# A change to a kernel

A Trainium2 kernel in Tile. Each change is traced through the code before it is run; then its result is given, and at the end why.

## The reference

~~~python
import numpy as np
import jax
import jax.numpy as jnp
def _softmax(x, axis=-1):
    return jax.nn.softmax(x, axis=axis)
def _gelu(x):
    return jax.nn.gelu(x, approximate=True)
def _silu(x):
    return jax.nn.silu(x)
def _sigmoid(x):
    return jax.nn.sigmoid(x)
def _layernorm(x, axis=-1, eps=1e-5):
    m = jnp.mean(x, axis=axis, keepdims=True)
    v = jnp.var(x, axis=axis, keepdims=True)
    return (x - m) / jnp.sqrt(v + eps)
def _scatter_add(tgt, idx, src, axis=0):
    return tgt.at[idx].add(src)
def _segment_sum(src, seg, n):
    return jax.ops.segment_sum(src, seg, n)
kernel_name = 'mk_adj_preln_d1_adj_256_ff77d3'
def setup_inputs(seed: int = 0):
    np.random.seed(seed)
    _w = jnp.asarray
    def _rec_inputs():
        import jax
        import jax.numpy as jnp
        _gk = jax.random.key(seed)
        x = 7.22e-05 + 1 * jax.random.normal(jax.random.fold_in(_gk, 1), (64, 256, 256), jnp.float32)
        _a = jax.random.bernoulli(jax.random.fold_in(_gk, 2), 0.0625, (64, 256, 256))
        _a = jnp.logical_or(_a, jnp.swapaxes(_a, -1, -2))
        _a = jnp.logical_or(_a, jnp.eye(256, dtype=bool))
        _af = _a.astype(jnp.float32)
        adj = _af
        return x, adj
    x, adj = _rec_inputs()
    def _L0_gnn_setup():
        import jax, jax.numpy as jnp
        import numpy as np
        from jax import lax
        DIM = 256
        EPS = 1e-05
        def _bn(h, g, b, m, v):
            scale = g / jnp.sqrt(v + EPS)
            return h * scale[None, :, None] + (b - m * scale)[None, :, None]
        def _conv1d(h, w, pad):
            return lax.conv_general_dilated(h, w, window_strides=(1,), padding=[(pad, pad)], dimension_numbers=('NCH', 'OIH', 'NCH'))
        key = jax.random.key(seed)
        ks = jax.random.split(key, 16)
        bs, n, d = (16, 2048, DIM)
        s = 0.05
        return {'x': jax.random.normal(ks[0], (bs, n, d), jnp.float32), 'mask': jnp.ones((bs, n, n), jnp.float32), 'w_se': jax.random.normal(ks[1], (3, d), jnp.float32) * s, 'b_se': jnp.zeros((3,), jnp.float32), 'conv1_w': jax.random.normal(ks[2], (d, d, 1), jnp.float32) * s, 'bn1_g': jnp.ones((d,), jnp.float32), 'bn1_b': jnp.zeros((d,), jnp.float32), 'bn1_m': jnp.zeros((d,), jnp.float32), 'bn1_v': jnp.ones((d,), jnp.float32), 'conv2_w': jax.random.normal(ks[3], (d, d, 17), jnp.float32) * s, 'bn2_g': jnp.ones((d,), jnp.float32), 'bn2_b': jnp.zeros((d,), jnp.float32), 'bn2_m': jnp.zeros((d,), jnp.float32), 'bn2_v': jnp.ones((d,), jnp.float32), 'w_msg': jax.random.normal(ks[4], (d, d), jnp.float32) * s, 'b_msg': jnp.zeros((d,), jnp.float32), 'w_ih': jax.random.normal(ks[5], (3 * d, 2 * d), jnp.float32) * s, 'b_ih': jnp.zeros((3 * d,), jnp.float32), 'w_hh': jax.random.normal(ks[6], (3 * d, d), jnp.float32) * s, 'b_hh': jnp.zeros((3 * d,), jnp.float32)}
    _L0_gnn_all = _L0_gnn_setup()
    _L0_gnn_in = {k: v for k, v in _L0_gnn_all.items() if k in ('w_se', 'b_se', 'conv1_w', 'bn1_g', 'bn1_b', 'bn1_m', 'bn1_v', 'conv2_w', 'bn2_g', 'bn2_b', 'bn2_m', 'bn2_v', 'w_msg', 'b_msg', 'w_ih', 'b_ih', 'w_hh', 'b_hh', )}
    del _L0_gnn_all
    return {
        "x": x,
        "adj": adj,
        "L0_gnn_w_se": _L0_gnn_in["w_se"],
        "L0_gnn_b_se": _L0_gnn_in["b_se"],
        "L0_gnn_conv1_w": _L0_gnn_in["conv1_w"],
        "L0_gnn_bn1_g": _L0_gnn_in["bn1_g"],
        "L0_gnn_bn1_b": _L0_gnn_in["bn1_b"],
        "L0_gnn_bn1_m": _L0_gnn_in["bn1_m"],
        "L0_gnn_bn1_v": _L0_gnn_in["bn1_v"],
        "L0_gnn_conv2_w": _L0_gnn_in["conv2_w"],
        "L0_gnn_bn2_g": _L0_gnn_in["bn2_g"],
        "L0_gnn_bn2_b": _L0_gnn_in["bn2_b"],
        "L0_gnn_bn2_m": _L0_gnn_in["bn2_m"],
        "L0_gnn_bn2_v": _L0_gnn_in["bn2_v"],
        "L0_gnn_w_msg": _L0_gnn_in["w_msg"],
        "L0_gnn_b_msg": _L0_gnn_in["b_msg"],
        "L0_gnn_w_ih": _L0_gnn_in["w_ih"],
        "L0_gnn_b_ih": _L0_gnn_in["b_ih"],
        "L0_gnn_w_hh": _L0_gnn_in["w_hh"],
        "L0_gnn_b_hh": _L0_gnn_in["b_hh"],
    }
def reference(x, adj, L0_gnn_w_se, L0_gnn_b_se, L0_gnn_conv1_w, L0_gnn_bn1_g, L0_gnn_bn1_b, L0_gnn_bn1_m, L0_gnn_bn1_v, L0_gnn_conv2_w, L0_gnn_bn2_g, L0_gnn_bn2_b, L0_gnn_bn2_m, L0_gnn_bn2_v, L0_gnn_w_msg, L0_gnn_b_msg, L0_gnn_w_ih, L0_gnn_b_ih, L0_gnn_w_hh, L0_gnn_b_hh):
    import jax
    import jax.numpy as jnp
    def _L0_gnn_ref(x, mask, w_se, b_se, conv1_w, bn1_g, bn1_b, bn1_m, bn1_v, conv2_w, bn2_g, bn2_b, bn2_m, bn2_v, w_msg, b_msg, w_ih, b_ih, w_hh, b_hh):
        import jax, jax.numpy as jnp
        import numpy as np
        from jax import lax
        DIM = 256
        EPS = 1e-05
        def _bn(h, g, b, m, v):
            scale = g / jnp.sqrt(v + EPS)
            return h * scale[None, :, None] + (b - m * scale)[None, :, None]
        def _conv1d(h, w, pad):
            return lax.conv_general_dilated(h, w, window_strides=(1,), padding=[(pad, pad)], dimension_numbers=('NCH', 'OIH', 'NCH'))
        d = x.shape[-1]
        xc = jnp.transpose(x, (0, 2, 1))
        h = _bn(_conv1d(xc, conv1_w, 0), bn1_g, bn1_b, bn1_m, bn1_v)
        h = jax.nn.relu(h)
        h = _bn(_conv1d(h, conv2_w, 8), bn2_g, bn2_b, bn2_m, bn2_v)
        x_conv = jnp.transpose(jax.nn.relu(h + xc), (0, 2, 1))
        s = x @ w_se.T + b_se
        sq = jnp.sum(s * s, axis=-1)
        dist = sq[:, :, None] + sq[:, None, :] - 2.0 * jnp.einsum('bnd,bmd->bnm', s, s)
        A = jnp.exp(-dist) * mask
        msg = jax.nn.relu(x @ w_msg.T + b_msg)
        x_nmp = jnp.einsum('bnm,bmd->bnd', A, msg)
        x_in = jnp.concatenate([x_conv, x_nmp], axis=-1)
        gi = x_in @ w_ih.T + b_ih
        gh = x @ w_hh.T + b_hh
        gi_r, gi_z, gi_n = (gi[..., :d], gi[..., d:2 * d], gi[..., 2 * d:])
        gh_r, gh_z, gh_n = (gh[..., :d], gh[..., d:2 * d], gh[..., 2 * d:])
        r = jax.nn.sigmoid(gi_r + gh_r)
        z = jax.nn.sigmoid(gi_z + gh_z)
        nn_ = jnp.tanh(gi_n + r * gh_n)
        return (1.0 - z) * nn_ + z * x
    h = jnp.maximum(_layernorm(x, axis=-1), 0.0)
    x = x + _L0_gnn_ref(h, adj, L0_gnn_w_se, L0_gnn_b_se, L0_gnn_conv1_w, L0_gnn_bn1_g, L0_gnn_bn1_b, L0_gnn_bn1_m, L0_gnn_bn1_v, L0_gnn_conv2_w, L0_gnn_bn2_g, L0_gnn_bn2_b, L0_gnn_bn2_m, L0_gnn_bn2_v, L0_gnn_w_msg, L0_gnn_b_msg, L0_gnn_w_ih, L0_gnn_b_ih, L0_gnn_w_hh, L0_gnn_b_hh)
    return x
~~~

## The kernel

This version passes the check below. Parts that the changes do not touch are left out, as marked.

~~~python
from collections import deque
from contextlib import ExitStack
import cmath
import math
import numpy as np
import concourse.bass as bass
import concourse.tile as tile
from concourse import mybir
from concourse.masks import make_identity
from concourse._compat import with_exitstack
FP = mybir.dt.float32
U16 = mybir.dt.uint16
AF = mybir.ActivationFunctionType
ALU = mybir.AluOpType
LN_EPS = 1e-5
BN_EPS = 1e-5
R2 = math.sqrt(0.5)
C8, T8 = math.cos(math.pi / 8), math.tan(math.pi / 8)
C16, T16 = math.cos(math.pi / 16), math.tan(math.pi / 16)
C5, T5 = math.cos(5 * math.pi / 16), math.tan(5 * math.pi / 16)
class Slots:
    def __init__(self, t, A, n, E):
        self.t = t.rearrange("p (a c n e) -> p a c n e", a=A, c=2, n=n)
    def among(self, a, b):
        s = Slots.__new__(Slots)
        s.t = self.t[:, a:b]
        return s
    def __call__(self, c, s, n=1, step=1):
        if c is None:
            v = self.t.rearrange("p a c n e -> p (a c) n e")
        else:
            v = self.t[:, :, c]
        return v[:, :, s:s + step * (n - 1) + 1:step, :]
class Fft:
    def __init__(self, vector, scalar):
        self.v, self.a = vector, scalar
    def stt(self, out, x, s, y):
        self.v.scalar_tensor_tensor(out, x, s, y, op0=ALU.mult, op1=ALU.add)
    def add(self, out, x, y):
        self.v.tensor_add(out, x, y)
    def sub(self, out, x, y):
        self.v.tensor_sub(out, x, y)
    def scale(self, x, s):
        self.a.mul(x, x, s)
    def odd(self, V, T, S):
        q = [self.sub(T(None, 0, 2), V(None, 6, 2), V(None, 2, 2)),
             self.add(T(None, 2, 2), V(None, 6, 2), V(None, 2, 2)),
             self.stt(V(None, 6, 2), T(None, 0, 2), -R2, V(None, 4, 2)),
             self.stt(V(None, 2, 2), T(None, 2, 2), -R2, V(None, 0, 2)),
             self.stt(V(None, 4, 2), T(None, 0, 2), R2, V(None, 4, 2)),
             self.stt(V(None, 0, 2), T(None, 2, 2), R2, V(None, 0, 2))]
        for h in (0, 2):
            q += [self.stt(T(None, h), V(None, h + 1), -T8, V(None, h + 5)),
                  self.stt(T(None, h + 1), V(None, h + 5), T8, V(None, h + 1))]
        for h in (0, 2):
            re, im, s = (T(None, h), T(None, h + 1), 1) if h == 0 else (T(None, h + 1), T(None, h), -1)
            q += [self.stt(V(None, h + 5), re, -s * C8, V(None, h + 4)),
                  self.stt(V(None, h + 1), im, -C8, V(None, h)),
                  self.stt(V(None, h + 4), re, s * C8, V(None, h + 4)),
                  self.stt(V(None, h), im, C8, V(None, h))]
        for h, t in ((0, T16), (2, T5)):
            q += [self.stt(T(0, h, 2), V(1, h, 2), -t, V(1, h + 4, 2)),
                  self.stt(T(1, h, 2), V(1, h + 4, 2), t, V(1, h, 2))]
        for h in range(4):
            c = C16 if h < 2 else C5
            re, im, s = (T(0, h), T(1, h), 1) if h % 2 == 0 else (T(1, h), T(0, h), -1)
            q += [self.stt(V(1, h + 4), re, -s * c, V(0, h + 4)),
                  self.stt(V(1, h), im, -c, V(0, h)),
                  self.stt(V(0, h + 4), re, s * c, V(0, h + 4)),
                  self.stt(V(0, h), im, c, V(0, h))]
        return q + [self.add(S(None, 0, 4), V(None, 4, 4), V(None, 0, 4))]
    def even(self, U, PT, T):
        return [self.add(PT(None, 0, 4), U(None, 4, 4), U(None, 0, 4)),
                self.sub(U(None, 0, 4), U(None, 4, 4), U(None, 0, 4)),
                self.add(T(None, 0, 2), PT(None, 0, 2), PT(None, 2, 2)),
                self.sub(PT(None, 2, 2), PT(None, 0, 2), PT(None, 2, 2)),
                self.sub(T(None, 2), U(None, 1), U(None, 3)),
                self.add(T(None, 3), U(None, 1), U(None, 3)),
                self.add(PT(None, 0), T(None, 0), T(None, 1)),
                self.sub(PT(None, 1), T(None, 0), T(None, 1)),
                self.stt(U(None, 1), T(None, 2), -R2, U(None, 0)),
                self.stt(U(None, 3), T(None, 3), -R2, U(None, 2)),
                self.stt(U(None, 0), T(None, 2), R2, U(None, 0)),
                self.stt(U(None, 2), T(None, 3), R2, U(None, 2)),
                self.sub(T(0, 0), PT(1, 2), PT(1, 3)),
                self.add(T(0, 1), PT(1, 2), PT(1, 3)),
                self.stt(T(1, 0, 2), U(1, 2, 2), -T8, U(1, 0, 2)),
                self.stt(T(1, 2, 2), U(1, 0, 2), T8, U(1, 2, 2)),
                self.stt(PT(1, 2), T(0, 0), -R2, PT(0, 2)),
                self.stt(PT(1, 3), T(0, 1), -R2, PT(0, 3)),
                self.stt(PT(0, 2), T(0, 0), R2, PT(0, 2)),
                self.stt(PT(0, 3), T(0, 1), R2, PT(0, 3)),
                self.stt(U(1, 0), T(1, 0), -C8, U(0, 0)),
                self.stt(U(1, 2), T(1, 2), -C8, U(0, 2)),
                self.stt(U(1, 1), T(1, 3), C8, U(0, 1)),
                self.stt(U(1, 3), T(1, 1), -C8, U(0, 3)),
                self.stt(U(0, 0), T(1, 0), C8, U(0, 0)),
                self.stt(U(0, 2), T(1, 2), C8, U(0, 2)),
                self.stt(U(0, 1), T(1, 3), -C8, U(0, 1)),
                self.stt(U(0, 3), T(1, 1), C8, U(0, 3)),
                self.add(U(1, 7), PT(0, 0), PT(1, 0)),
                self.sub(PT(1, 0), PT(0, 0), PT(1, 0)),
                self.add(U(None, 6), PT(None, 2), PT(None, 3)),
                self.add(U(0, 7), PT(0, 1), PT(1, 1)),
                self.add(U(None, 4, 2), U(None, 0, 2), U(None, 2, 2))]
    def branch_back(self, Y, T, h):
        t = T5 if h else T16
        b = h // 2
        d = (lambda c, s, n=1: T(c, s, n))
        q = [self.sub(d(0, 0, 2), Y(0, h, 2), Y(1, h, 2)),
             self.sub(d(0, 2, 2), Y(0, h + 4, 2), Y(1, h + 4, 2)),
             self.add(Y(0, h, 2), Y(0, h, 2), Y(1, h, 2)),
             self.add(Y(0, h + 4, 2), Y(0, h + 4, 2), Y(1, h + 4, 2)),
             self.stt(Y(1, h, 2), d(0, 2, 2), t, d(0, 0, 2)),
             self.stt(Y(1, h + 4, 2), d(0, 0, 2), -t, d(0, 2, 2))]
        q += [self.sub(T(0, 0, 2), Y(0, h, 2, 4), Y(0, h + 1, 2, 4)),
              self.sub(T(1, 0), Y(1, h), Y(1, h + 5)),
              self.add(T(1, 1), Y(1, h + 4), Y(1, h + 1)),
              self.add(Y(0, h, 2, 4), Y(0, h, 2, 4), Y(0, h + 1, 2, 4)),
              self.add(Y(1, h), Y(1, h), Y(1, h + 5)),
              self.sub(Y(1, h + 4), Y(1, h + 4), Y(1, h + 1)),
              self.stt(Y(None, h + 1), T(None, 1), T8, T(None, 0)),
              self.stt(Y(None, h + 5), T(None, 0), -T8, T(None, 1))]
        return q
    def odd_back(self, Y, T):
        q = []
        for c, ro in ((0, 1.0), (1, C5 / C16)):
            q += [self.stt(T(c, 0), Y(c, 2), -ro, Y(c, 0)),
                  self.stt(T(c, 2), Y(c, 6), -ro, Y(c, 4)),
                  self.stt(T(c, 1), Y(c, 7), -ro, Y(c, 1)),
                  self.stt(T(c, 3), Y(c, 3), ro, Y(c, 5)),
                  self.stt(Y(c, 0), Y(c, 2), ro, Y(c, 0)),
                  self.stt(Y(c, 4), Y(c, 6), ro, Y(c, 4)),
                  self.stt(Y(c, 1), Y(c, 7), ro, Y(c, 1)),
                  self.stt(Y(c, 5), Y(c, 3), -ro, Y(c, 5))]
        q += [self.add(Y(None, 2, 2), T(None, 0, 2), T(None, 2, 2)),
              self.sub(Y(None, 6, 2), T(None, 2, 2), T(None, 0, 2))]
        return q
    def odd_factors(self, Y):
        return [self.scale(Y(c, s, 2, 4), f) for c, s, f in (
            (0, 1, C8), (1, 0, C16), (1, 1, C16 * C8), (0, 2, R2), (0, 3, R2 * C8), (1, 2, R2 * C16),
            (1, 3, R2 * C16 * C8))]
# ... lines 143 to 156 left out
    def q_factors(self, Y):
        return [self.scale(Y(c, s, 2, 2), f) for c, s, f in ((0, 1, R2), (1, 0, C8), (1, 1, R2 * C8))]
    def p_back(self, Y, T):
        return [self.sub(T(0, 0), Y(1, 4), Y(0, 4)),
# ... lines 161 to 171 left out
                self.sub(Y(0, 6, 2), T(0, 0, 2), Y(0, 6, 2))]
    def join(self, Yu, Yv, T, part):
        yu, yv, t = (lambda s, v=v: v(None, s, 4).rearrange("p (o g) n e -> p o g (n e)", o=2)[:, :, part]
                     for v in (Yu, Yv, T))
        return [self.add(t(0), yu(4), yu(0)),
                self.sub(yu(4), yu(4), yu(0)),
                self.sub(yv(0), t(0), yv(0)),
                self.sub(yv(4), yu(4), yv(4))]
WIDTH = {FP: 4, U16: 2}
class Task:
    __slots__ = ("engine", "call", "cost", "size", "preds", "succs", "late", "first", "begin", "done")
    def __init__(self, engine, call, cost, size, first):
        self.engine, self.call, self.cost, self.size, self.first = engine, call, cost, size, first
        self.preds, self.succs, self.late = set(), [], math.inf
class Proxy:
    def __init__(self, rec, name):
        self.rec, self.name = rec, name
    def __getattr__(self, op):
        return lambda *args, **kw: self.rec.record(self.name, op, args, kw)
class Recorder:
    LANES = 8
    TURN = 1.9
    CALM = 20.0
    LAG = {"tensor": 0.25, "vector": 0.14, "scalar": 0.16, "gpsimd": 0.2, "sync": 0.0}
    OWN = {"tensor": 0.0, "vector": 0.12, "scalar": 0.12, "gpsimd": 0.1, "sync": 0.0}
    def __init__(self, nc):
        self.nc, self.tasks, self.live, self.masks = nc, [], {}, {}
        self.first, self.planned, self.dma = None, 0, 2.3
        self.lanes = [deque([0.0] * self.LANES) for _ in range(2)]
        self.free = dict.fromkeys(self.LAG, 0.0)
        self.last, self.behind = {}, None
        for name in ("tensor", "vector", "scalar", "gpsimd", "sync"):
            setattr(self, name, Proxy(self, name))
# ... lines 205 to 233 left out
    def run(self, ap):
        n = WIDTH[ap.dtype]
        for step, count in reversed(list(ap.ap)):
            if step * WIDTH[ap.dtype] != n and count > 1:
                break
            n *= count
        return n
    def share(self, *aps):
        dims = [next((n for _, n in ap.ap if n > 1), 1) for ap in aps]
        return max(k for k in range(1, 17) if all(n % k == 0 for n in dims))
# ... lines 244 to 246 left out
        m, keep = self.mask(ap), []
# ... lines 248 to 264 left out
        size = 0
# ... lines 266 to 304 left out
    def lag(self, u, v):
        return 0.0 if u.size else (self.OWN if u.engine == v.engine else self.LAG)[u.engine]
    def cost(self, t):
        return 3.2 + t.size if t.size else t.cost
    def plan(self, fixed=False):
# ... lines 310 to 327 left out
        def enable(k):
            at = max((T[p].done + self.lag(T[p], T[k]) for p in T[k].preds), default=0.0)
            ready[T[k].engine].append((at, k))
# ... lines 331 to 336 left out
        def when(e, at, t):
            now = max(free[e], at)
            if t.size:
                now = max(now, self.lanes[e == "gpsimd"][0])
                if e != "gpsimd" and self.pace + self.CALM < t.late < math.inf:
                    now = max(now, self.dma - 1.0)
            return now
# ... lines 344 to 377 left out
        return order
    def emit(self, fixed=False):
        for k in self.plan(fixed):
            self.tasks[k].call()
ROOTS = [cmath.exp(1j * math.pi * (f + 8 * h + 16 * c) / 16) for f in (1, 5) for c in (0, 1) for h in (0, 1)]
ROOTS += [cmath.exp(1j * math.pi * (f + 8 * c) / 8) for c in (0, 1) for f in (1, 5)]
ROOTS += [cmath.exp(1j * math.pi * (1 + 4 * c) / 4) for c in (0, 1)] + [1j]
def filter_points(bins, taps):
    cols = []
    for n in bins:
        z = [(ROOTS[n] if n < 15 else 1.0) ** (taps - 1 - t) for t in range(taps)]
        if n < 15:
            cols += [[v.real for v in z], [v.imag - v.real for v in z], [-v.real - v.imag for v in z]]
        else:
            cols += [[1.0] * taps, [(-1.0) ** (taps - 1 - t) for t in range(taps)]]
    return np.array(cols, np.float64).T
# ... lines 394 to 412 left out
):
    nc = Recorder(tc.nc)
    P = 128
    B, N, D = x.shape
    G = 2
    GB = 8
    PB = GB // G
    NB = B // GB
    NP = B // G
    DC = D // P
    MC = N // P
    W = G * N
    TAPS = c2_wT.shape[1]
    SE = se_wT.shape[1]
    KD = 3 * SE
    Q = 32
    L = 16
    NW = N // L
    BINS = 16
    assert DC == 2 and MC == 2 and W == 512 and B % GB == 0 and KD <= Q
    assert TAPS == L + 1 and NW == 16
    const = ctx.enter_context(tc.tile_pool(name="const", bufs=1))
    psum = ctx.enter_context(tc.tile_pool(name="psum", bufs=1, space=bass.MemoryType.PSUM))
    dram = ctx.enter_context(tc.tile_pool(name="dram", bufs=1, space=bass.MemoryType.DRAM))
    ctx.enter_context(tc.nc.allow_non_contiguous_dma(reason="vectors with channels on partitions"))
    ctx.enter_context(tc.manual_schedule())
    class Ring:
        def __init__(self, tiles):
            self.tiles, self.n = list(tiles), -1
        def __call__(self):
            self.n += 1
            return self.tiles[self.n % len(self.tiles)]
    def keep(name, *dims):
        return const.tile([P, *dims], FP, name=name)
    SL = GB * DC * L * NW
    Ut, Vt = (keep(n, SL) for n in ("U", "V"))
    PTt, Svt, Tt = (keep(n, SL // 2) for n in ("PT", "Sv", "T"))
    fft = Fft(nc.vector, nc.scalar)
    ident = keep("ident", P)
    make_identity(tc.nc, ident)
    neg_half = keep("neg_half", G * MC)
    nc.gpsimd.memset(neg_half, -0.5)
    w_ih = keep("w_ih", 2 * DC, 3 * D)
    w_hh = keep("w_hh", DC, 3 * D)
    w_c1 = keep("w_c1", DC, D)
    w_msg = keep("w_msg", DC, D + SE)
    b_msg = keep("b_msg", D + SE)
    Z = keep("z", 2, G * MC, Q)
    ZT = keep("zT", (1 + MC) * P)
    h1 = keep("h1", G * DC, L, NW + 2)
    x_rows, adj_rows = keep("x", G * MC, D), keep("adj", G * MC, N)
    e_tile, msg_tile = keep("e", G, MC, N), keep("msg", G, MC, D + SE)
    hts = Ring(keep(f"hT{k}", DC, W) for k in range(6))
    st, mv, rstd, shift = (Ring(keep(f"{name}{k}", *dims) for k in range(2)) for name, dims in (
        ("st", (G * MC, 6)), ("mv", (G * MC, 2)), ("rstd", (G * MC,)), ("shift", (G * MC,))))
    SLOTS = 9
    WARM = 24
    slots = [keep(f"wb{k}", DC, D) for k in range(SLOTS)]
    aux = Ring(psum.tile([P, W], FP, name=f"aux{k}") for k in range(4))
    acc = Ring(psum.tile([P, 2, W], FP, name=f"acc{k}") for k in range(2))
    stage_ctx = ExitStack()
    stage = stage_ctx.enter_context(tc.tile_pool(name="stage", bufs=1))
    adjh = keep("adjh", 2 * MC * W // 2).bitcast(U16).rearrange("p (k w) -> p k w", w=W)
    IN = ("h", "xc", "xn")
    U, V = (Slots(t, GB * DC, L // 2, NW) for t in (Ut, Vt))
    PT, Sv, T = (Slots(t, GB * DC, L // 4, NW) for t in (PTt, Svt, Tt))
    Yu = V
    def rows(t, g):
        return t[g].rearrange("(b h c) d -> h b (c d)", h=L // 2, c=MC)
    def row_tile(t, g):
        return t[:, g * MC:(g + 1) * MC, :].rearrange("p c d -> p (c d)")
    def graph(t, g):
        return t[:, g * N:(g + 1) * N]
    def chunk(t, g, c):
        return t[:, g * N + c * P:g * N + (c + 1) * P]
    SPARE = {k + 1: t[:, SL // 4:] for k, t in enumerate((Tt, Svt, PTt))}
    X, ADJ, HT, XNM, STATS = {}, {}, {}, {}, {}
    def load_rows(t, src, i, eng, rows=rows):
        for g in range(G):
            eng.dma_start(out=row_tile(t, g), in_=rows(src, G * i + g))
    def blocks(t, g):
        return t[g].rearrange("(b h c) d -> b h (c d)", h=L // 2, c=MC)
    def load_x(i, eng=nc.sync):
        if i >= NP:
            return
        X[i] = SPARE[i].rearrange("p (q d) -> p q d", d=D) if i in SPARE else x_rows
        load_rows(X[i], x, i, eng, blocks if i <= PB else rows)
    BY_DMA = 4
    ADJD = {}
    def turn_adj(i):
        if i >= NP:
            return
        nc.sync.dma_start_transpose(out=halves, in_=adj[G * i:G * (i + 1)].rearrange("g n m -> (g n) m").bitcast(U16))
        ADJD[i] = halves_d()
        nc.sync.dma_start(out=ADJD[i].rearrange("k p n -> p k n"), in_=halves)
    def load_adj(i, eng=nc.gpsimd):
        if i >= NP:
            return
        if i < BY_DMA:
            load_rows(adj_rows, adj, i, eng)
            return
        for q in range(2 * MC):
            v = ADJD[i].rearrange("k (a h q) n -> q h (k a) n", a=2 * MC, h=L // 2)
            nc.sync.dma_start(out=adjh[:, q], in_=v[q])
    def join_adj(i):
        if not BY_DMA <= i < NP:
            return
        v = adj_rows.bitcast(U16).rearrange("p (g c) (n j) -> p j c g n", g=G, j=2)
        u = adjh.rearrange("p (c j) (g n) -> p j c g n", j=2, g=G)
        for j in range(2):
            nc.scalar.copy(v[:, j], u[:, j])
    halves_d = Ring(dram.tile([2 * MC, P, W], U16, name=f"halves_d{k}") for k in range(6))
    KG = P // TAPS
    NG = -(-P // KG)
    FULL = NG - 1
    MAIN = KG * TAPS // 16 * 16
    PARTS = [(0, FULL // 6), (FULL // 6, FULL // 3), (FULL // 3, FULL)]
    PASSES = [range(0, 6), range(6, 12), range(12, 16)]
    taps = stage.tile([KG * TAPS, NG, DC, D], FP, name="taps")
    evicted = Ring(stage.tile([P, W], FP, name=f"fo{k}") for k in range(8))
    bank_points = [filter_points(p, TAPS) for p in PASSES]
    points = [stage.tile([P, KG * f.shape[1]], FP, name=f"points{n}") for n, f in enumerate(bank_points)]
    def load_taps(dc, a, b, eng):
        v = c2_wT[dc * P + a * KG:dc * P + b * KG].rearrange("(g k) t o -> (k t) g o", k=KG)
        eng.dma_start(out=taps[:MAIN, a:b, dc, :], in_=v[:MAIN])
    def load_last_taps(dc, eng):
        v = c2_wT[dc * P:dc * P + FULL * KG].rearrange("(g k) t o -> (k t) g o", k=KG)
        eng.dma_start(out=taps[MAIN:KG * TAPS, :FULL, dc, :], in_=v[MAIN:])
    def load_last_group(dc, eng):
        last = c2_wT[dc * P + FULL * KG:(dc + 1) * P]
        eng.dma_start(out=taps[:last.shape[0] * TAPS, FULL, dc, :], in_=last.rearrange("k t o -> (k t) o"))
    def load_points(n, eng):
        f = bank_points[n]
        m = np.zeros((P, KG, f.shape[1]), np.float32)
        for k in range(KG):
            m[k * TAPS:(k + 1) * TAPS, k] = f
        eng.dma_start(out=points[n], in_=tc.nc.inline_tensor(m.reshape(P, -1), name=f"points{n}").ap())
    ROWS = {}
    def load_vectors(name, srcs, eng):
        n = [v.shape[0] // P for v in srcs]
        t = const.tile([sum(n), P], FP, name=f"{name}_rows")
        for j, v in enumerate(srcs):
            a = sum(n[:j])
            eng.dma_start(out=t[a:a + n[j]], in_=v.rearrange("(k p) -> k p", p=P))
        ROWS[name] = t, n
    nc.first = 0
    nc.gpsimd.memset(e_tile[:, 0], 0.0)
    load_vectors("bn1", bn1, nc.gpsimd)
    load_vectors("bn2", bn2 + [ih_b, hh_b], nc.gpsimd)
    nc.scalar.dma_start(out=w_c1, in_=c1_wT.rearrange("(k p) o -> p k o", p=P))
    for j in range(PB):
        load_x(j)
    load_points(0, nc.scalar)
    for dc, eng in ((0, nc.sync), (1, nc.scalar)):
        load_taps(dc, *PARTS[0], eng)
        load_last_taps(dc, eng)
    for n in range(1, len(PASSES)):
        load_points(n, nc.scalar)
    for part in PARTS[1:]:
        load_taps(0, *part, nc.sync)
        load_taps(1, *part, nc.scalar)
    load_last_group(0, nc.sync)
    load_last_group(1, nc.scalar)
    nc.first = None
    nc.gpsimd.memset(Z, 0.0)
    nc.gpsimd.memset(Z[:, 0, :, 2 * SE:KD], 1.0)
    nc.gpsimd.memset(Z[:, 1:, :, SE:2 * SE], 1.0)
    nc.gpsimd.memset(h1, 0.0)
    nc.scalar.activation(keep("unused", 1), neg_half[:, :1], AF.Relu)
    mm, transpose = nc.tensor.matmul, (lambda p, v: nc.tensor.transpose(p, v, ident))
    p = aux()
    for _ in range(WARM):
        mm(p[:, :P], e_tile[:, 0, 0, :P], e_tile[:, 0, 0, :P], start=True, stop=True)
    def columns(name):
        t, n = ROWS[name]
        k = sum(n)
        p = aux()
        nc.tensor.transpose(p[:, :k], t, ident[:k, :k])
        c = keep(f"{name}_columns", k)
        nc.vector.tensor_copy(c, p[:, :k])
        return [c[:, sum(n[:j]):sum(n[:j + 1])] for j in range(len(n))]
    def stats(i):
        if i >= NP:
# ... lines 596 to 606 left out
    def norm(i):
        stats(i)
        for j in range(G * MC):
            nc.vector.tensor_scalar(X[i][:, j, :], X[i][:, j, :], STATS[i][1][:, j, 0:1], STATS[i][2][:, j:j + 1],
                                    ALU.subtract, ALU.mult)
    def fold_bn(params, name, factor=1.0):
        g, b, m, v = params
        scale, shift = keep(f"{name}_scale", DC), keep(f"{name}_shift", DC)
        nc.vector.tensor_scalar(scale, v, BN_EPS, None, ALU.add)
        nc.gpsimd.tensor_tensor(scale, scale, neg_half[:, :DC], ALU.pow)
        nc.vector.tensor_mul(scale, scale, g)
        nc.vector.tensor_mul(shift, m, scale)
        nc.vector.tensor_sub(shift, b, shift)
        if factor != 1.0:
            nc.vector.tensor_scalar(scale, scale, factor, None, ALU.mult)
        return scale, shift
    def transpose_h(i):
        HT[i] = hts()
        for dc in range(DC):
            p = aux()
            for j in range(G * MC):
                transpose(chunk(p, j // MC, j % MC), X[i][:, j, dc * P:(dc + 1) * P])
            t = HT[i][:, dc, :].rearrange("p (q h b) -> p q h b", h=L // 2, b=NW)
            u = p.rearrange("p (q b h) -> p q h b", h=L // 2, b=NW)
            if i == 0:
# ... lines 632 to 634 left out
    HP = P // 2
    def turn_h(i):
        if i >= NP:
            return
        h = hh.bitcast(FP).rearrange("p k (q d) -> p k q d", d=HP)
        for q in range(G * MC):
            nc.scalar.activation(h[:, :, q], X[i][:, q, :].rearrange("p (k d) -> p k d", d=HP), AF.Relu,
                                 scale=STATS[i][2][:, q:q + 1], bias=STATS[i][3][:, q:q + 1])
        nc.sync.dma_start_transpose(out=halves.rearrange("p k (q n) -> p (k q) n", n=P),
                                    in_=hh.bitcast(FP).rearrange("p k d -> p (k d)").bitcast(U16))
        load_x(i + 1)
    def sort_h(i):
        if i >= NP:
            return
        for j in range(2):
            for k in range(2):
                nc.sync.dma_start(out=hh[k * HP:(k + 1) * HP, j::2, :], in_=halves[j::2, k::2, :])
    def join_h(i):
        if i >= NP:
            return
        HT[i] = hts()
        v = HT[i].bitcast(U16).rearrange("p c (n j) -> p j c n", j=2)
        u = hh.rearrange("p (c j) n -> p j c n", j=2)
        for j in range(2):
            nc.scalar.copy(v[:, j], u[:, j])
    def conv1(i, both=None):
# ... lines 661 to 663 left out
        qs = [p[:, o] if both else aux() for o in range(DC)]
        for o, q in enumerate(qs):
            for k in range(DC):
                mm(q, w_c1[:, k, o * P:(o + 1) * P], HT[i][:, k, :], start=(k == 0), stop=(k == DC - 1))
        for o, q in enumerate(qs):
            v = h1.rearrange("p (g o) s b -> p o g s b", o=DC)[:, o, :, :, 1:1 + NW]
            u = q.rearrange("p (g s b) -> p g s b", g=G, b=NW)
            if i == 0:
                nc.vector.tensor_scalar(v, u, s1[:, o:o + 1], h1_shift[:, o:o + 1], ALU.mult, ALU.add)
# ... lines 673 to 675 left out
    def split(i):
        if i >= NP:
            return
        j = i % PB
        hv = h1.rearrange("p a (c h) b -> p (a c) h b", c=2)
        A = slice(2 * G * j * DC, 2 * G * (j + 1) * DC)
        for s, b in ((4, 0), (0, 1)):
            a, bb = hv[:, :, s:s + 4, b:b + NW], hv[:, :, s:s + 4, b + 1:b + 1 + NW]
            fft.sub(V(None, s, 4)[:, A], a, bb)
            fft.add(U(None, s, 4)[:, A], a, bb)
    def forward(k, kinds=(0, 1)):
        a = GB * DC // 2
        u, v, pt, sv, t = (s.among(k * a, (k + 1) * a) for s in (U, V, PT, Sv, T))
        if 0 in kinds:
            fft.odd(v, t, sv)
        if 1 in kinds:
            fft.even(u, pt, t)
    filt = [dram.tile([P, f.shape[1], DC, D], FP, name=f"filt{n}") for n, f in enumerate(bank_points)]
    def filters(p, m, g, eng):
        kinds = filt[m].shape[1]
        size = min(KG, P - g * KG)
        for dc in range(DC):
            mm(p[:size * kinds, dc * D:(dc + 1) * D], points[m][:size * TAPS, :size * kinds],
               taps[:size * TAPS, g, dc, :], start=dc == 0, stop=True, skip_group_check=True)
        t = evicted()
        nc.scalar.copy(t[:size * kinds], p[:size * kinds])
        eng.dma_start(
            out=filt[m][g * KG:g * KG + size].rearrange("k t c o -> (k t) (c o)"), in_=t[:size * kinds])
    free = deque(range(SLOTS))
    WB = deque()
    TURNS = []
    for m in range(0, BINS // 2, 2):
        TURNS += [(n, 0) for n in range(2 * m, 2 * m + 4)]
        for n in range(2 * m, 2 * m + 4, 2):
            TURNS += [(k, kind) for kind in (1, 2) for k in (n, n + 1) if (k, kind) != (BINS - 1, 2)]
    pending = deque()
    def load_kinds(count=SLOTS):
        for _ in range(count):
            if not (free and pending):
                return
            n, kind = pending.popleft()
            WB.append((free.popleft(), n, kind))
            m = n // len(PASSES[0])
            nc.sync.dma_start(out=slots[WB[-1][0]], in_=filt[m][:, 3 * (n - PASSES[m][0]) + kind])
    def operands(n):
        if n < 8:
            c, h = n // 2 % 2, n // 4 * 2 + n % 2
            return Sv(c, h), V(c, 4 + h), V(c, h)
        if n < 12:
            c, h = (n - 8) // 2, n % 2
            return U(c, 4 + h), U(c, h), U(c, 2 + h)
        if n < 14:
            return U(n - 12, 6), PT(n - 12, 2), PT(n - 12, 3)
        if n == 14:
            return U(0, 7), PT(0, 1), PT(1, 1)
        return U(1, 7), PT(1, 0), None
    OPEN = {}
    def product(p, n, kind, start):
        k, a, b = WB.popleft()
        assert (a, b) == (n, kind)
        for o in range(DC):
            for c in range(DC):
                mm(p[:, (n % 2 * DC + o) * P:(n % 2 * DC + o + 1) * P], slots[k][:, c, o * P:(o + 1) * P],
                   operands(n)[kind][:, c::DC, 0, :], start=start and not (o or c), stop=c == DC - 1,
                   skip_group_check=True)
        free.append(k)
        load_kinds(2)
    def begin(m):
        p = OPEN[m] = acc()
        for n in (2 * m, 2 * m + 1):
            product(p[:, 0], n, 0, n % 2 == 0)
        nc.scalar.copy(p[:, 1], p[:, 0])
    def complete(m):
        p = OPEN.pop(m)
        for kind in (1, 2):
            for n in (2 * m, 2 * m + 1):
                if operands(n)[kind] is not None:
                    product(p[:, 2 - kind], n, kind, False)
        re, im = (p[:, c].rearrange("p (n a e) -> p a n e", n=2, e=NW) for c in range(2))
        if m < 4:
            nc.scalar.copy(Yv(m % 2, m // 2 * 2, 2), re)
            nc.scalar.copy(Yv(m % 2, 4 + m // 2 * 2, 2), im)
        elif m < 6:
            nc.scalar.copy(Yu(m - 4, 0, 2), re)
# ... lines 760 to 769 left out
    def xcv(j, o):
        return Yvt[:, (o * GB + G * j) * N:(o * GB + G * (j + 1)) * N]
    def join(i):
        j = i % PB
        fft.join(Yu, Yv, T, slice(2 * G * j, 2 * G * (j + 1)))
        for o in range(DC):
            v = xcv(j, o)
            nc.vector.scalar_tensor_tensor(v, v, s2[:, o:o + 1], HT[i][:, o, :], op0=ALU.mult, op1=ALU.add)
            nc.scalar.activation(v, v, AF.Relu, bias=h2_shift[:, o:o + 1])
    def message(i):
        if i >= NP:
            return
        for g in range(G):
            for c in range(MC):
                p = aux()
                for k in range(DC):
                    mm(p[:, :D + SE], chunk(HT[i][:, k], g, c), w_msg[:, k, :], start=(k == 0), stop=(k == DC - 1))
                nc.vector.tensor_add(msg_tile[:, g, c], p[:, :D + SE], b_msg)
        s = msg_tile[:, :, :, D:]
        flat = s.rearrange("p g c s -> p (g c) s")
        nc.scalar.mul(Z[:, 0, :, :SE], flat, -2.0)
        nc.scalar.activation(Z[:, 0, :, SE:2 * SE], flat, AF.Square)
        nc.scalar.copy(Z[:, 1, :, :SE], flat)
        nc.scalar.activation(Z[:, 1, :, 2 * SE:KD], flat, AF.Square)
        for g in range(G):
            nc.scalar.activation(msg_tile[:, g, :, :D], msg_tile[:, g, :, :D], AF.Relu)
# ... lines 796 to 806 left out
    def affinity(i):
        if i >= NP:
            return
        for g in range(G):
            for c in range(MC):
                q = g * MC + c
                p = aux()
                rows_q = slice(q * Q, q * Q + KD)
                mm(p[:, :N], ZT[rows_q, :P], ZT[rows_q, P:], start=True, stop=True)
                nc.scalar.activation(e_tile[:, g, c], p[:, :N], AF.Exp, scale=-1.0)
        for g in range(G):
            for c in range(MC):
                e = e_tile[:, g, c].rearrange("p (c h b) -> p c h b", c=MC, b=NW)
                nc.vector.tensor_mul(e, e, adj_rows[:, g * MC + c].rearrange("p (b h c) -> p c h b", c=MC, b=NW))
        if i < BY_DMA:
            at = adjh.bitcast(FP).rearrange("p a n -> p (a n)").rearrange("p (g c n) -> p g c n", g=G, c=MC)
            for g in range(G):
                q = aux()
                for c in range(MC):
                    for r in range(MC):
                        transpose(q[:, c * N + r * P:c * N + (r + 1) * P], e_tile[:, g, r, c * P:(c + 1) * P])
                nc.scalar.copy(at[:, g].rearrange("p c n -> p (c n)"), q)
        if i + 1 < BY_DMA:
            load_adj(i + 1)
    def aggregate(i):
        if i >= NP:
            return
        XNM[i] = xnms()
        at = e_tile
        if i < BY_DMA:
            at = adjh.bitcast(FP).rearrange("p a n -> p (a n)").rearrange("p (g c n) -> p g c n", g=G, c=MC)
        for dc in range(DC):
            p = aux()
            for g in range(G):
                for c in range(MC):
                    mm(graph(p, g), msg_tile[:, g, c, dc * P:(dc + 1) * P], at[:, g, c, :],
                       start=(c == 0), stop=(c == MC - 1))
            nc.scalar.activation(XNM[i][:, dc, :], p, AF.Copy)
    SUM, ROLE = {}, {}
    def block(i, name, c, g):
        if name == "h":
            return HT[i][:, c, g * N:(g + 1) * N]
        if name == "xn":
            return XNM[i][:, c, g * N:(g + 1) * N]
        o = (c * GB + G * (i % PB) + g) * N
        return Yvt[:, o:o + N]
    def roles():
        if len(free) == SLOTS:
            ROLE.clear()
            for r in ("ah", "axn", "axc", "bh", "bxn", "bxc", "e", "tz0", "tz1"):
                ROLE[r] = free.popleft()
    def give(*names):
        for r in names:
            free.append(ROLE.pop(r))
    def two(t):
        return t.rearrange("p c d -> p (c d)").rearrange("p (j n) -> p j n", n=N)
    def corners(i, name):
        if name == "xc":
            v = Yvt.rearrange("p (q n) -> p q n", n=N)
            q = G * (i % PB)
            return v[:, q:q + GB + 2:GB + 1], v[:, q + 1:q + 2]
        v = (HT if name == "h" else XNM)[i].rearrange("p c (g n) -> p (c g) n", n=N)
        return v[:, 0:4:3], v[:, 1:2]
    def sums(i, name):
        t = SUM[i, name] = [two(slots[ROLE[r + name]]) for r in "ab"]
        v, w = corners(i, name)
        nc.vector.tensor_add(t[0], v, w.to_broadcast([P, 2, N]))
        for k, u in ((0, block(i, name, 1, 1)), (1, block(i, name, 1, 0))):
            nc.vector.tensor_add(t[1][:, k], t[0][:, 0] if k == 0 else t[1][:, 0], u)
    def weight(gate, name, c, m):
        w, k = (w_hh, c) if name == "h" else (w_ih, (DC if name == "xn" else 0) + c)
        return w[:, k, gate * D + m * P:gate * D + (m + 1) * P]
    def extra(gate, name, n):
        return w_x[:, n, IN.index(name), gate]
# ... lines 881 to 895 left out
    RZ = ((0, 0, ("h", "xn", "xc")), (1, 1, ("h", "xn", "xc")))
    NH = ((0, 2, ("xn", "xc")), (1, 2, ("h",)))
    def part(p, k, i, unit, start=False):
        terms = [(half, gate, name) for name in ("h", "xn", "xc") for half, gate, names in unit if name in names]
        for n, (half, gate, name) in enumerate(terms):
            w, v = factors(k, i, gate, name)
            mm(p[:, half * N:(half + 1) * N], w, v, start=start and n == 0, stop=n >= len(terms) - 2,
               skip_group_check=True)
# ... lines 904 to 906 left out
            def at(c, m):
                return v[:, :, c].rearrange("p s (y f) -> p s y f", y=3)[:, :, :, m * P:(m + 1) * P]
# ... lines 909 to 915 left out
    def seven(i, unit, opened):
        A = acc()
        part(A[:, 0], 1, i, unit, True)
        E = acc()
# ... lines 920 to 933 left out
    def halfs(p, k):
        return p[:, :, k * N:(k + 1) * N]
    def pieces(t):
        return t.rearrange("p (g n) -> p g n", n=N)
    def gates(i, between=None):
        tr, gn = tr_tile, gn_tile
        tz = [slots[ROLE[f"tz{dc}"]].rearrange("p c d -> p (c d)") for dc in range(DC)]
        def rz(dc, p):
            for gate, t in ((0, tr[:, dc]), (1, tz[dc])):
                nc.scalar.activation(pieces(t), halfs(p, gate), AF.Tanh,
                                     bias=b_rz[:, gate * DC + dc:gate * DC + dc + 1], scale=0.5 - dc)
        def n(dc, p):
            g = gn[:, dc]
            nc.scalar.activation(pieces(g), halfs(p, 1), AF.Identity,
                                 bias=b_hh[:, 2 * DC + dc:2 * DC + dc + 1], scale=1.0 - 2 * dc)
            nc.vector.scalar_tensor_tensor(g, tr[:, dc], 1.0, g, op0=ALU.add, op1=ALU.mult)
            nc.vector.scalar_tensor_tensor(pieces(g), pieces(g), 0.5, halfs(p, 0), op0=ALU.mult,
                                           op1=ALU.subtract if dc else ALU.add)
            nc.scalar.activation(g, g, AF.Tanh, bias=b_ih[:, 2 * DC + dc:2 * DC + dc + 1])
            d = tr[:, dc]
            nc.vector.tensor_sub(d, HT[i][:, dc], g)
            nc.vector.scalar_tensor_tensor(d, tz[dc], 1.0, d, op0=ALU.add, op1=ALU.mult)
            nc.vector.scalar_tensor_tensor(d, d, 0.5, g, op0=ALU.mult, op1=ALU.add)
            if i + 1 < NP:
                u = d.bitcast(U16).rearrange("p (n j) -> p j n", j=2)
                for j in range(2):
                    nc.scalar.copy(back.bitcast(U16).rearrange("p (c j n) -> p c j n", c=DC, j=2)[:, dc, j], u[:, j])
        seven(i, RZ, rz)
        if between:
            between()
        seven(i, NH, n)
    def finish(i):
        if i + 1 < NP:
            t = gn_tile.rearrange("p c n -> p (c n)").bitcast(U16)
            nc.sync.dma_start_transpose(out=t.rearrange("p (k n) -> p k n", n=P), in_=back.bitcast(U16))
            if i % PB < PB - 1:
                deliver(i)
            return
        for g in range(G):
            p = aux()
            for c in range(MC):
                for dc in range(DC):
                    transpose(p[:, c * D + dc * P:c * D + (dc + 1) * P], chunk(tr_tile[:, dc], g, c))
            nc.vector.tensor_add(row_tile(x_rows, g), p, row_tile(x_rows, g))
            nc.sync.dma_start(out=rows(out, G * i + g), in_=row_tile(x_rows, g))
    def deliver(i):
        y = back.rearrange("p (q d) -> p q d", d=D)
        t = gn_tile.rearrange("p c n -> p (c n)").bitcast(U16)
        v = y.bitcast(U16).rearrange("p q (c d j) -> p j c q d", c=DC, j=2)
        u = t.rearrange("p (c j q d) -> p j c q d", j=2, c=DC, d=P)
        for j in range(2):
            nc.scalar.copy(v[:, j], u[:, j])
        for g in range(G):
            nc.gpsimd.dma_start(out=row_tile(y, g), in_=rows(x, G * i + g), accum_op=ALU.add)
            nc.gpsimd.dma_start(out=rows(out, G * i + g), in_=row_tile(y, g))
    FIRST = PARTS[1][1]
    steps = deque((m, g) for g in range(FIRST) for m in range(len(PASSES)))
    steps.extend((m, g) for m in range(len(PASSES)) for g in range(FIRST, NG))
    banks = [0]
    def filter_steps(n):
        for _ in range(n):
            banks[0] += 1
            p = acc()[:, 0] if banks[0] % 3 == 0 else aux()
            filters(p, *steps.popleft(), nc.gpsimd if len(steps) % 2 else nc.sync)
    norm(0)
    bn1 = columns("bn1")
    s1, h1_shift = fold_bn(bn1, "bn1")
    for j in range(PB):
        if j > 0:
            norm(j)
        transpose_h(j)
        conv1(j, True)
        split(j)
        filter_steps((1, 2, 3, 3)[j])
    *bn2, b_ih, b_hh = columns("bn2")
    s2, h2_shift = fold_bn(bn2, "bn2", 1.0 / L)
    b_rz = keep("b_rz", 2 * DC)
    nc.vector.tensor_add(b_rz, b_ih[:, :2 * DC], b_hh[:, :2 * DC])
    nc.vector.tensor_scalar(b_rz, b_rz, 0.5, None, ALU.mult)
    nc.gpsimd.dma_start(out=w_msg[:, :, D:], in_=se_wT.rearrange("(k p) s -> p k s", p=P))
    for t, v in ((b_msg[:, :D], msg_b), (b_msg[:, D:], se_b)):
        nc.gpsimd.dma_start(out=t, in_=bass.AP(tensor=v.tensor, offset=v.offset, ap=[[0, P], [1, v.shape[0]]]))
    nc.sync.dma_start(out=w_msg[:, :, :D], in_=msg_wT.rearrange("(k p) o -> p k o", p=P))
    load_adj(0, nc.sync)
    load_x(PB)
    forward(0)
    forward(1)
    filter_steps(len(steps) - (NG - FIRST) - 4)
    pending.extend(TURNS)
    load_kinds()
    message(0)
    filter_steps(8)
    embed(0)
    filter_steps(4)
    affinity(0)
    filter_steps(len(steps))
    nc.emit()
    stage_ctx.close()
    late = ctx.enter_context(tc.tile_pool(name="late", bufs=1, reuse_waits="tile"))
    Yvt = late.tile([P, SL], FP, name="Yv")
    Yv = Slots(Yvt, GB * DC, L // 2, NW)
    w_x = late.tile([P, 3, len(IN), 3, P], FP, name="w_x")
    xnms = Ring(late.tile([P, DC, W], FP, name=f"xnm{k}") for k in range(2))
    gn_tile, tr_tile = (late.tile([P, DC, W], FP, name=n) for n in ("gn", "tr"))
    back = late.tile([P, DC * W], FP, name="back")
    hh, halves = (late.tile([P, 2 * MC, W], U16, name=n) for n in ("hh", "halves"))
    for b in range(NB):
        i = b * PB
        nxt = i + PB
        if b > 0:
            finish(i - 1)
        begin(0)
        begin(1)
        complete(0)
        if b > 0:
            embed(i)
        complete(1)
        fft.branch_back(Yv, T, 0)
        begin(2)
        if b > 0:
            affinity(i)
            load_adj(i + 1)
            give("tz0", "tz1")
        begin(3)
        complete(2)
        complete(3)
        if b == 0:
            norm(nxt)
        fft.branch_back(Yv, T, 2)
        fft.odd_back(Yv, T)
        aggregate(i)
        begin(4)
        begin(5)
        if b > 0:
            join_adj(i + 1)
        else:
            nc.gpsimd.dma_start(out=w_hh, in_=hh_wT.rearrange("(k p) o -> p k o", p=P))
            nc.gpsimd.dma_start(out=w_ih, in_=ih_wT.rearrange("(k p) o -> p k o", p=P))
            weight_sums()
        complete(4)
        message(i + 1)
        complete(5)
        fft.q_back(Yu, T)
        fft.odd_factors(Yv)
        begin(6)
        begin(7)
# ... lines 1080 to 1117 left out
        def between():
            affinity(i + 2)
            join_h(nxt + 1)
            stats(nxt + 2)
# ... lines 1122 to 1133 left out
        def between():
            join_h(nxt + 2)
            join_adj(i + 3)
            message(i + 3)
            stats(nxt + 3)
# ... lines 1139 to 1148 left out
        def between():
            affinity(i + 3)
            join_h(nxt + 3)
            conv1(nxt + 3)
            split(nxt + 3)
            if b + 1 < NB:
                forward(1)
            stats(nxt + 4)
# ... lines 1157 to 1167 left out
        def between():
            join_adj(nxt)
            message(nxt)
# ... lines 1171 to 1176 left out
def kernel(**inputs):
# ... lines 1178 to 1203 left out
    for name, v in layout.items():
        v = _np.ascontiguousarray(v)
        arrays[f"in_{name}_dram"] = v
        a[name] = nc.dram_tensor(f"in_{name}_dram", v.shape, _mybir.dt.from_np(v.dtype), kind="ExternalInput").ap()
    out = nc.dram_tensor("out_0_dram", x.shape, _mybir.dt.from_np(_np.dtype("float32")), kind="ExternalOutput").ap()
# ... lines 1209 to 1216 left out
~~~

## The check

Each version is built for the chip and then run in the instruction-level simulator with its race detector on. The run must end, and the outputs must be finite and agree with the reference within bounds. A version can fail by a data race, a semaphore race, a deadlock, NaN or inf, wrong values, a read of memory that it has not written, or a refusal by the build. The simulator fills memory that was never written with NaN and refuses most reads of bytes that still belong to an earlier tile. Tile gives a tile its slot at its first write; tiles of one tag take their slots in the order in which the code first writes them, while other ready work may be reordered; a deadlock over slots is found when the kernel is built.

## Change 1, to the kernel above

~~~diff
--- before.py
+++ after.py
@@ -466,7 +466,7 @@
     st, mv, rstd, shift = (Ring(keep(f"{name}{k}", *dims) for k in range(2)) for name, dims in (
         ("st", (G * MC, 6)), ("mv", (G * MC, 2)), ("rstd", (G * MC,)), ("shift", (G * MC,))))
     SLOTS = 9
-    WARM = 24
+    WARM = 35
     slots = [keep(f"wb{k}", DC, D) for k in range(SLOTS)]
     aux = Ring(psum.tile([P, W], FP, name=f"aux{k}") for k in range(4))
     acc = Ring(psum.tile([P, 2, W], FP, name=f"acc{k}") for k in range(2))
@@ -474,6 +474,8 @@
     stage = stage_ctx.enter_context(tc.tile_pool(name="stage", bufs=1))
     adjh = keep("adjh", 2 * MC * W // 2).bitcast(U16).rearrange("p (k w) -> p k w", w=W)
     IN = ("h", "xc", "xn")
+    Yvt = keep("Yv", SL)
+    Yv = Slots(Yvt, GB * DC, L // 2, NW)
     U, V = (Slots(t, GB * DC, L // 2, NW) for t in (Ut, Vt))
     PT, Sv, T = (Slots(t, GB * DC, L // 4, NW) for t in (PTt, Svt, Tt))
     Yu = V
@@ -528,10 +530,14 @@
     MAIN = KG * TAPS // 16 * 16
     PARTS = [(0, FULL // 6), (FULL // 6, FULL // 3), (FULL // 3, FULL)]
     PASSES = [range(0, 6), range(6, 12), range(12, 16)]
+    KINDS = 3 * BINS
+    LAST = P - FULL * KG
     taps = stage.tile([KG * TAPS, NG, DC, D], FP, name="taps")
-    evicted = Ring(stage.tile([P, W], FP, name=f"fo{k}") for k in range(8))
+    evicted = Ring(Yvt[:, k * W:(k + 1) * W] for k in range(8))
     bank_points = [filter_points(p, TAPS) for p in PASSES]
-    points = [stage.tile([P, KG * f.shape[1]], FP, name=f"points{n}") for n, f in enumerate(bank_points)]
+    bank_points.append(filter_points(range(BINS), TAPS))
+    points = [stage.tile([P, (KG if n < len(PASSES) else LAST) * f.shape[1]], FP, name=f"points{n}")
+              for n, f in enumerate(bank_points)]
     def load_taps(dc, a, b, eng):
         v = c2_wT[dc * P + a * KG:dc * P + b * KG].rearrange("(g k) t o -> (k t) g o", k=KG)
         eng.dma_start(out=taps[:MAIN, a:b, dc, :], in_=v[:MAIN])
@@ -543,8 +549,8 @@
         eng.dma_start(out=taps[:last.shape[0] * TAPS, FULL, dc, :], in_=last.rearrange("k t o -> (k t) o"))
     def load_points(n, eng):
         f = bank_points[n]
-        m = np.zeros((P, KG, f.shape[1]), np.float32)
-        for k in range(KG):
+        m = np.zeros((P, KG if n < len(PASSES) else LAST, f.shape[1]), np.float32)
+        for k in range(m.shape[1]):
             m[k * TAPS:(k + 1) * TAPS, k] = f
         eng.dma_start(out=points[n], in_=tc.nc.inline_tensor(m.reshape(P, -1), name=f"points{n}").ap())
     ROWS = {}
@@ -566,7 +572,7 @@
     for dc, eng in ((0, nc.sync), (1, nc.scalar)):
         load_taps(dc, *PARTS[0], eng)
         load_last_taps(dc, eng)
-    for n in range(1, len(PASSES)):
+    for n in range(1, len(PASSES) + 1):
         load_points(n, nc.scalar)
     for part in PARTS[1:]:
         load_taps(0, *part, nc.sync)
@@ -690,9 +696,10 @@
             fft.odd(v, t, sv)
         if 1 in kinds:
             fft.even(u, pt, t)
-    filt = [dram.tile([P, f.shape[1], DC, D], FP, name=f"filt{n}") for n, f in enumerate(bank_points)]
+    filt = dram.tile([P, KINDS, DC, D], FP, name="filt")
+    kept = [slice(3 * r[0], 3 * r[0] + bank_points[n].shape[1]) for n, r in enumerate(PASSES + [range(BINS)])]
     def filters(p, m, g, eng):
-        kinds = filt[m].shape[1]
+        kinds = bank_points[m].shape[1]
         size = min(KG, P - g * KG)
         for dc in range(DC):
             mm(p[:size * kinds, dc * D:(dc + 1) * D], points[m][:size * TAPS, :size * kinds],
@@ -700,7 +707,7 @@
         t = evicted()
         nc.scalar.copy(t[:size * kinds], p[:size * kinds])
         eng.dma_start(
-            out=filt[m][g * KG:g * KG + size].rearrange("k t c o -> (k t) (c o)"), in_=t[:size * kinds])
+            out=filt[g * KG:g * KG + size, kept[m]].rearrange("k t c o -> k t (c o)"), in_=t[:size * kinds])
     free = deque(range(SLOTS))
     WB = deque()
     TURNS = []
@@ -715,8 +722,7 @@
                 return
             n, kind = pending.popleft()
             WB.append((free.popleft(), n, kind))
-            m = n // len(PASSES[0])
-            nc.sync.dma_start(out=slots[WB[-1][0]], in_=filt[m][:, 3 * (n - PASSES[m][0]) + kind])
+            nc.sync.dma_start(out=slots[WB[-1][0]], in_=filt[:, 3 * n + kind])
     def operands(n):
         if n < 8:
             c, h = n // 2 % 2, n // 4 * 2 + n % 2
@@ -988,7 +994,9 @@
             nc.gpsimd.dma_start(out=rows(out, G * i + g), in_=row_tile(y, g))
     FIRST = PARTS[1][1]
     steps = deque((m, g) for g in range(FIRST) for m in range(len(PASSES)))
-    steps.extend((m, g) for m in range(len(PASSES)) for g in range(FIRST, NG))
+    steps.extend((0, g) for g in range(FIRST, FULL))
+    steps.append((len(PASSES), FULL))
+    steps.extend((m, g) for m in range(1, len(PASSES)) for g in range(FIRST, FULL))
     banks = [0]
     def filter_steps(n):
         for _ in range(n):
@@ -1016,9 +1024,10 @@
     nc.sync.dma_start(out=w_msg[:, :, :D], in_=msg_wT.rearrange("(k p) o -> p k o", p=P))
     load_adj(0, nc.sync)
     load_x(PB)
-    forward(0)
-    forward(1)
-    filter_steps(len(steps) - (NG - FIRST) - 4)
+    for kind in (0, 1):
+        for k in range(2):
+            forward(k, (kind,))
+    filter_steps(len(steps) - (FULL - FIRST) - 4)
     pending.extend(TURNS)
     load_kinds()
     message(0)
@@ -1027,16 +1036,6 @@
     filter_steps(4)
     affinity(0)
     filter_steps(len(steps))
-    nc.emit()
-    stage_ctx.close()
-    late = ctx.enter_context(tc.tile_pool(name="late", bufs=1, reuse_waits="tile"))
-    Yvt = late.tile([P, SL], FP, name="Yv")
-    Yv = Slots(Yvt, GB * DC, L // 2, NW)
-    w_x = late.tile([P, 3, len(IN), 3, P], FP, name="w_x")
-    xnms = Ring(late.tile([P, DC, W], FP, name=f"xnm{k}") for k in range(2))
-    gn_tile, tr_tile = (late.tile([P, DC, W], FP, name=n) for n in ("gn", "tr"))
-    back = late.tile([P, DC * W], FP, name="back")
-    hh, halves = (late.tile([P, 2 * MC, W], U16, name=n) for n in ("hh", "halves"))
     for b in range(NB):
         i = b * PB
         nxt = i + PB
@@ -1061,6 +1060,15 @@
             norm(nxt)
         fft.branch_back(Yv, T, 2)
         fft.odd_back(Yv, T)
+        if b == 0:
+            nc.emit()
+            stage_ctx.close()
+            late = ctx.enter_context(tc.tile_pool(name="late", bufs=1, reuse_waits="tile"))
+            w_x = late.tile([P, 3, len(IN), 3, P], FP, name="w_x")
+            xnms = Ring(late.tile([P, DC, W], FP, name=f"xnm{k}") for k in range(2))
+            gn_tile, tr_tile = (late.tile([P, DC, W], FP, name=n) for n in ("gn", "tr"))
+            back = late.tile([P, DC * W], FP, name="back")
+            hh, halves = (late.tile([P, 2 * MC, W], U16, name=n) for n in ("hh", "halves"))
         aggregate(i)
         begin(4)
         begin(5)
~~~

### Trace

1. The hunks in order.
- `WARM` 24 to 35: more matmuls on `e_tile`, one aux bank.
- `Yvt`/`Yv` move from `late` to `const`.
- `KINDS`, `LAST`; `evicted` becomes slices of `Yvt`; a fourth `bank_points` and `points` entry.
- `load_points` sizes its array by pass; it is called for n = 3 also.
- `filt` becomes one DRAM tile, with column slices `kept`; `filters` takes its width from `bank_points` and stores with a 3-D pattern; `load_kinds` reads `filt[:, 3 * n + kind]`.
- `steps` puts the last group in one step for all bins.
- `forward` goes by kind first; the count before `load_kinds()` changes.
- `nc.emit()`, `stage_ctx.close()` and the `late` tiles move inside b == 0, after `odd_back`.

2. Constants. TAPS = 17, KG = 128 // 17 = 7, NG = 19, FULL = 18, LAST = 128 - 126 = 2. `PARTS` is (0,3), (3,6), (6,18), so FIRST = 6. Point widths are 18, 18, 9 + 2 = 11, and 45 + 2 = 47. KINDS is 48. `kept` is 0:18, 18:36, 36:47, 0:47.

3. Does the fourth pass fit its operands? `filters(p, 3, 18, eng)` has kinds = 47, size = min(7, 2) = 2. The stationary operand is `points[3][:34, :94]`, and the tile is exactly 2 * 47 = 94 wide. The moving operand is `taps[:34, 18, dc, :]`, which `load_last_group` writes for both dc. The output is 94 partitions, two halves of 256 columns in one bank. `m[k*17:(k+1)*17, k] = f` assigns a 17 x 47 block for k = 0 and 1. All in bounds.

4. Does the second half keep the first? `start=dc == 0` clears the bank's bits on three quadrants; the dc = 1 matmul finds clear bits at its columns and overwrites. That agrees with the Trainium skill's PSUM page, where one `first_mm` per bank and disjoint columns is a valid idiom.

5. The store. Its output is `filt[g*7:g*7+7, 0:18]` as [7, 18, 512] and its input is [126, 512]. Can the DMA take different shapes of equal count? `rows(out, ...)` gives [8, 16, 512] against the [128, 512] `row_tile` in the same manner, so the form is in use. Partition k*kinds + t goes to (k, t), matching the column order k-then-t in `points`. For the last step, [2, 47, 512] meets [94, 512].

6. Is each filter entry written before its read? For channels 0..125 the passes 0, 1, 2 cover columns 0..46 at g = 0..17: 18 early steps, then 12, then 24. For channels 126 and 127 the single step writes 0..46. Column 47 is never written; it would be n = 15, kind 2, which `TURNS` excludes. For n = 15, kind 1 the read is column 46. The old mapping (pass base plus 3 * local n + kind) equals 3n + kind.

7. Program order against `load_kinds()`. Total steps are 18 + 12 + 1 + 24 = 55. The loop over j takes 1+2+3+3 = 9, leaving 46; the next call takes 46 - 12 - 4 = 30, so 39 are done and 16 remain. Pass 0 and the last group end at step 31. The first nine turns touch n = 0..3 only, all pass 0, columns up to 11. Remaining steps are 8 + 4 + 4 = 16, all before `begin(0)`, whose `product` calls issue the next loads. No load precedes its writers in program order. `record` and `mask` are partly left out; how they bound the strided DRAM overlap is not shown.

8. Does `evicted` collide with the FFT data? The slices are k * 512 for k = 0..7, ending at 4096 = SL (8*2*16*16). The first later writer is `nc.scalar.copy(Yv(m % 2, ...), re)` in `complete(0)`. It overwrites bytes that store DMAs may still read. Both are views of one `Yvt` tile, so the tracked overlap makes the copy wait for the store. The copies of step 9 onto slot 0 wait on step 1's store in the same way. Coverage of `Yv` before `branch_back(Yv, T, 0)`: `complete(0)` and `complete(1)` write c = 0 and 1, entries 0, 1, 4, 5, which are the entries that branch reads with h = 0. For h = 2, `complete(2)` and `complete(3)` supply 2, 3, 6, 7.

9. Is a late tile used before it exists? For b = 0 the lines ahead of the emit are `begin`, `complete(0..3)`, both `branch_back` calls, `norm(4)`, `odd_back`. The visible bodies use `acc`, `slots`, `filt`, `Sv`, `V`, `Yv`, `T`, the `STATS` tiles, and `X[4]` = `x_rows`. The first late user is `aggregate(0)`, through `xnms()`, after the pool opens. The `embed`, `affinity` and `give` calls are guarded by b > 0. The hidden middle of `stats` runs before the emit for i = 0..3 as well, so it cannot need the late tiles. `taps` and `points` have no use after the last filter step.

10. Space, in bytes, because the total is near the limit. Large const tiles: U, V, PT, Sv, T 57344; weights 12288 + 6144 + 2048 + 2072 + 1036; hT 24576; slots 18432; adjh, x, adj, e 16384; msg 4144; h1 4608; Z, ZT, ident 3072; about 152148, plus small ones. Late was 16384 + 13824 + 7*4096 = 58880 and is now 42496, with 16384 added to const: the same 58880. The stage phase was 38912 + 16384 + points 512 + 512 + 320 = 56640; now it is 16384 + 38912 + 1728 = 57024, below 58880. The peak does not grow, although the margin under about 212992 is thin. Exact placement of const tiles first written after stage is not shown.

11. The forward order. `odd` uses V, T, Sv; `even` uses U, PT, T. Running odd(0), odd(1), even(0), even(1) shares only T within a half, and each call writes its T entries before reading them. `X[1..3]` in the spare halves were consumed by `transpose_h`. Nothing changes in value.

12. Accumulator bits. `complete` adds onto `p[:, 1]`, which ScalarE filled, with no start. Are its bits set? The skill says ScalarE writes leave bits alone. The two acc tiles got full writes in both banks from `conv1(j, True)`: with the ring as printed, and assuming the hidden line takes one acc, j = 0 gets tile 0 and j = 1 gets tile 1. Filters use only `[:, 0]`. Now 18 filter steps take acc instead of 19, so later parity swaps, but both second banks are alike. `seven` is partly hidden.

13. `WARM`: 35 writes with start to one aux bank by one engine; the next user of that bank is ordered by tile tracking. The operand `e_tile[:, 0]` is memset.

14. Weighing. No visible line reads unwritten bytes or changes a value. The riskiest new access is the ScalarE write of `Yv` over slices still being stored, closed by both being views of the tracked `Yvt` tile. The remaining doubt is the tight SBUF placement and the hidden recorder masks on the joined `filt`. The forecast is a pass.

Verdict before the run: it passes the check (chance of passing: 85 in 100).

### Result

The version passed the check.

## Why change 1 passed

A near version produced NaN or inf:

~~~text
NonfiniteError: filt_136 has 1024 nan elements, 1.5625%
~~~

From that version to this one:

~~~diff
--- before.py
+++ after.py
@@ -995,6 +995,7 @@
     FIRST = PARTS[1][1]
     steps = deque((m, g) for g in range(FIRST) for m in range(len(PASSES)))
-    steps.extend((m, g) for m in range(len(PASSES)) for g in range(FIRST, FULL))
+    steps.extend((0, g) for g in range(FIRST, FULL))
     steps.append((len(PASSES), FULL))
+    steps.extend((m, g) for m in range(1, len(PASSES)) for g in range(FIRST, FULL))
     banks = [0]
     def filter_steps(n):
@@ -1024,7 +1025,8 @@
     load_adj(0, nc.sync)
     load_x(PB)
-    forward(0)
-    forward(1)
-    filter_steps(len(steps) - (NG - FIRST) - 4)
+    for kind in (0, 1):
+        for k in range(2):
+            forward(k, (kind,))
+    filter_steps(len(steps) - (FULL - FIRST) - 4)
     pending.extend(TURNS)
     load_kinds()
@@ -1035,12 +1037,4 @@
     affinity(0)
     filter_steps(len(steps))
-    nc.emit()
-    stage_ctx.close()
-    late = ctx.enter_context(tc.tile_pool(name="late", bufs=1, reuse_waits="tile"))
-    w_x = late.tile([P, 3, len(IN), 3, P], FP, name="w_x")
-    xnms = Ring(late.tile([P, DC, W], FP, name=f"xnm{k}") for k in range(2))
-    gn_tile, tr_tile = (late.tile([P, DC, W], FP, name=n) for n in ("gn", "tr"))
-    back = late.tile([P, DC * W], FP, name="back")
-    hh, halves = (late.tile([P, 2 * MC, W], U16, name=n) for n in ("hh", "halves"))
     for b in range(NB):
         i = b * PB
@@ -1067,4 +1061,13 @@
         fft.branch_back(Yv, T, 2)
         fft.odd_back(Yv, T)
+        if b == 0:
+            nc.emit()
+            stage_ctx.close()
+            late = ctx.enter_context(tc.tile_pool(name="late", bufs=1, reuse_waits="tile"))
+            w_x = late.tile([P, 3, len(IN), 3, P], FP, name="w_x")
+            xnms = Ring(late.tile([P, DC, W], FP, name=f"xnm{k}") for k in range(2))
+            gn_tile, tr_tile = (late.tile([P, DC, W], FP, name=n) for n in ("gn", "tr"))
+            back = late.tile([P, DC * W], FP, name="back")
+            hh, halves = (late.tile([P, 2 * MC, W], U16, name=n) for n in ("hh", "halves"))
         aggregate(i)
         begin(4)
~~~

The change merges three DRAM filter tiles into `filt`, and one step, `(len(PASSES), FULL)`, writes channels 126 and 127 for every bin. The first `load_kinds()` reads all 128 channels of `filt[:, 3 * n + kind]`, so that step must be recorded earlier. Its `steps.append` stands after pass 0, making it number 18 + 12 + 1 = 31. At the load 9 + 30 = 39 of 55 steps are recorded, so pass 0 and the last group are complete.

The near version appended it after all three passes, as number 55. Its call recorded 46 - 13 - 4 = 29 more, 38 in all, so the first load preceded the writer in program order. One loaded kind has 128 * 512 = 65536 elements, and two unwritten channels give 2 * 512 = 1024, which is 1.5625%, exactly the message. The message does not name the instruction; the first such load is the likely reader. The rule comes from the code's order and the NaN fill of unwritten memory. The count change and the moved emit do not cause it: 30 instead of 29 would still leave number 55 unrecorded.

On a chip. No chip run of this version is shown, and a pass in the simulator leaves that open.

The trace in hindsight. The forecast was right. Step 7 decided it: 39 steps are recorded before the load, and the last group is number 31. One false detail there: "columns up to 11". The nine turns are four of kind 0, four for n = 0 and 1, and `(2, 1)`, so the highest column read is 9; the conclusion stands. Step 13 names the wrong guard: the warm-up bank is next written by a TensorE filter matmul, and Tile gives two TensorE writes to one bank queue order only, which is enough here. Step 14 called the `Yv` overwrite the riskiest access, while the near run broke at the last group's order, which step 7 had closed. The pass settles the space doubt of step 10 and, for the checker, the `filt` tracking doubt of steps 7 and 14. Steps 7, 9 and 12 rested partly on left-out lines (`record`, `mask`, `stats`, `conv1`, `seven`).

To carry over. When separate DRAM tiles are merged and one late step writes some rows for all columns, count that step's place in the issue order against the first load that reads all rows.
